# A change to a kernel

A Trainium2 kernel in Tile. Each change is traced through the code before it is run; then its result is given, and at the end why.

## The kernel

This version passes the check below. Parts that the changes do not touch are left out, as marked.

~~~python
from contextlib import ExitStack
import numpy as np
import concourse.bass as bass
import concourse.tile as tile
from concourse import mybir
from concourse._compat import with_exitstack
from concourse.masks import make_identity
F32 = mybir.dt.float32
AF = mybir.ActivationFunctionType
ALU = mybir.AluOpType
AX = mybir.AxisListType
PSUM = bass.MemoryType.PSUM
P = 128
B, S, D = 8, 256, 512
ST = S // P
CT = D // P
# ... lines 17 to 31 left out
RVEC = [("a_bv", 512), ("a_bo", 512), ("c_bv", 512), ("c_bo", 512), ("b2", 512), ("pg_b", 256)]
NRV = sum(n for _, n in RVEC)
RCOL, _at = {}, 0
for _n, _w in RVEC:
    RCOL[_n] = _at
# ... lines 37 to 39 left out
def ln_stats(g, pool, xb):
    nc = g.nc
    stats = pool.tile([P, ST, 6], F32, tag="ln_stats", name="ln_stats")
    mv = pool.tile([P, ST, 2], F32, tag="ln_mv", name="ln_mv")
    rstd = pool.tile([P, ST], F32, tag="ln_rstd", name="ln_rstd")
    for st in range(ST):
        nc.vector.bn_stats(stats[:, st, :], xb[:, st, :])
        nc.vector.bn_aggr(mv[:, st, :], stats[:, st, :])
    nc.scalar.activation(rstd, mv[:, :, 1], AF.Ln, bias=g.eps)
    nc.scalar.activation(rstd, rstd, AF.Exp, scale=-0.5)
    return mv, rstd
def ln_apply(g, xb, st_, xn):
    mv, rstd = st_
    for st in range(ST):
        g.nc.vector.tensor_scalar(
            xn[:, st, :], xb[:, st, :], mv[:, st, 0:1], rstd[:, st : st + 1],
# ... lines 56 to 65 stand in the diff
                nc.tensor.transpose(
                    tp[:, j, st * P : (st + 1) * P], xn[:, st, ct * P : (ct + 1) * P], g.ident
                )
        for j in range(2):
            ct = 2 * c2 + j
            nc.scalar.activation(
                dst[:, ct, off : off + S], tp[:, j, :], AF.Identity,
# ... lines 73 to 80 stand in the diff
    def put(self, slot, fn):
        self.at.setdefault(slot, []).append(fn)
    def run(self, slot):
        for fn in self.at.pop(slot, ()):
            fn()
    def until(self, slot):
        for at in sorted(k for k in self.at if k <= slot):
            self.run(at)
def stage_l0(g, pools):
    nc, I = g.nc, g.I
    X = {}
    DH, NP, L = 64, 8, D
    wp, wk, sm, ps = pools("l0w", 1), pools("l0", 2), pools("l0s", 4), g.psum("l0p")
    Wqk = {}
    Wv = [wp.tile([P, 4, ST, 512], F32, name=f"wv{h}") for h in range(2)]
# ... lines 96 to 98 left out
        X[b] = wk.tile([P, ST, L], F32, tag="x", name="x", bufs=3)
# ... lines 100 to 115 left out
    qs, ks, vs, avs, sms, pts = {}, {}, {}, {}, {}, {}
    n_ev = 0
    def evac(dst, src):
        nonlocal n_ev
        if n_ev % 2:
            nc.scalar.copy(dst, src)
        else:
            nc.vector.tensor_copy(dst, src)
        n_ev += 1
    def qk(b, pr, t):
        zb, u = X[b], us[b]
        pp = ps.tile([P, L], F32, tag="mm", name="qkp", bufs=3)
# ... lines 128 to 141 left out
    def v(b, half, lt):
        if lt == 0:
            vs[b, half] = wk.tile([P, 4, 512], F32, tag="vT", name="vT", bufs=2)
        zb, u = X[b], us[b]
        m0 = 2 * (lt // 2)
        vp = ps.tile([P, 512], F32, tag="mm", name="vp", bufs=3)
        for i, src in enumerate((zb, u)):
            for k in range(ST):
                nc.tensor.matmul(
                    vp, lhsT=src[:, k, lt * P : (lt + 1) * P], rhs=Wv[half][:, m0 + i, k, :],
                    start=(i == 0 and k == 0), stop=(i == 1 and k == ST - 1),
                )
        evac(vs[b, half][:, lt, :], vp)
# ... lines 155 to 165 left out
            nmax = sm.tile([P, 2], F32, tag="nmax", name="nmax")
            nc.vector.tensor_reduce(nmax, sp, AX.X, ALU.max, negate=True)
            pe = wk.tile([P, 2, L], F32, tag="pe", name="pe", bufs=4)
            ssum = sm.tile([P, 2], F32, tag="ssum", name="ssum")
# ... lines 170 to 174 left out
            rinv = sm.tile([P, 2], F32, tag="rinv", name="rinv")
# ... lines 176 to 182 left out
    def transposes(b, pr, hf):
        pes = sms.pop((b, pr, hf))
        out = []
        for h in range(2):
            pt = wk.tile([P, 4, 2, P], F32, tag="pt", name="pt", bufs=3)
            for j2 in range(2):
                tp = ps.tile([P, 2, 2, P], F32, tag="mm", name="tp", bufs=3)
                for j in range(2):
                    jt = 2 * j2 + j
                    for i in range(2):
                        nc.tensor.transpose(
                            tp[:, j, i, :], pes[i][:, h, jt * P : (jt + 1) * P], g.ident
                        )
                evac(pt[:, 2 * j2 : 2 * j2 + 2], tp)
            out.append(pt)
        pts[b, pr, hf] = out
    def values(b, pr, hf):
        pt = pts.pop((b, pr, hf))
        if hf == 0:
            avs[b, pr, 0] = ps.tile([P, L], F32, tag="av", name="av", bufs=1)
        av = avs[b, pr, 0]
        vT = vs[b, pr // 4]
        ic = slice(hf * 256, hf * 256 + 256)
        for jt in range(4):
            for h in range(2):
                col = (2 * (pr % 4) + h) * DH
                nc.tensor.matmul(
                    av[h * DH : (h + 1) * DH, ic], lhsT=vT[:, jt, col : col + DH],
                    rhs=pt[h][:, jt].rearrange("p i c -> p (i c)"), start=(jt == 0), stop=(jt == 3),
                )
        if hf == 1:
            a = avs[b, pr] = wk.tile([P, L], F32, tag="av_sb", name="av_sb", bufs=8)
            nc.vector.tensor_copy(a, av)
    def out_proj(b, mt):
        zb = X[b]
        op = ps.tile([P, L], F32, tag="mm", name="op", bufs=3)
# ... lines 219 to 229 left out
        mp = ps.tile([P, L], F32, tag="mm", name="mp", bufs=3)
        for k in range(ST):
            nc.tensor.matmul(mp, lhsT=ones, rhs=zb[:, k, :], start=(k == 0), stop=(k == ST - 1))
        sqs[b] = wk.tile([P, ST, L], F32, tag="sq", name="sq", bufs=1)
# ... lines 234 to 238 left out
        vp = ps.tile([P, L], F32, tag="mm", name="vp", bufs=3)
        for k in range(ST):
            nc.tensor.matmul(vp, lhsT=ones, rhs=sqs[b][:, k, :], start=(k == 0), stop=(k == ST - 1))
        rs = wk.tile([P, L], F32, tag="rs", name="rs", bufs=1)
        nc.scalar.activation(rs, vp, AF.Ln, bias=g.eps)
        nc.scalar.activation(rs, rs, AF.Exp, scale=-0.5)
# ... lines 245 to 247 left out
        g.x1[b] = g.dram([P, ST, D], f"x1_{b}")
# ... lines 249 to 251 left out
    fill = Filler()
# ... lines 253 to 270 left out
    every = [(b, pr, hf) for b in range(B) for pr in range(NP) for hf in range(2)]
# ... lines 272 to 278 left out
    for n, at in enumerate(every):
# ... lines 280 to 288 left out
def proj_T(g, ps, w, src, emit):
    for c2 in range(CT // 2):
        pp = ps.tile([P, 2, S], F32, tag="mm", name="proj", bufs=3)
        for j in range(2):
            o = (2 * c2 + j) * P
            for k in range(CT):
                g.nc.tensor.matmul(
                    pp[:, j, :], lhsT=w[:, k, o : o + P], rhs=src[:, k, :],
# ... lines 297 to 314 stand in the diff
    "bones": (P,), "bmean": (P,), "cmean": (P,),
# ... lines 316 to 329 stand in the diff
            if len(shape) == 2:
                v = v.rearrange("p (a b) -> p a b", a=shape[0])
# ... lines 332 to 334 left out
            at += n
            if name in ("maa_w1", "decay_w1"):
                nc.gpsimd.dma_start(out=v, in_=I[name].rearrange("(k p) f -> p k f", p=P))
            elif name != "bfa":
                nc.gpsimd.dma_start(out=v, in_=I[name])
        for ct in range(CT):
# ... lines 341 to 347 stand in the diff
        wk, sm, ps = pools("tm", 2), pools("tms", 2), g.psum("tmp")
        w1, w2, w2g, d1, d2, s0, bones, bmean, cmean, esel, gsel, bfa = self.c.values()
        def xn(name):
# ... lines 351 to 358 stand in the diff
            nc.sync.dma_start(out=x, in_=g.x1[b])
        def norm(b):
            t_["st", b] = ln_stats(g, sm, t_["xi", b])
# ... lines 362 to 370 stand in the diff
            sx = t_["sx", b] = cp.tile([P, CT, S], F32, tag="sx", name="sx")
            nc.vector.tensor_tensor(sx, xs[:, :, 0:S], xa, ALU.subtract)
            xf = t_["xxx", b] = xn("xxx")
            for ct in range(CT):
                nc.vector.scalar_tensor_tensor(
                    xf[:, ct, :], sx[:, ct, :], g.pv("maa_x", ct), xa[:, ct, :], ALU.mult, ALU.add
                )
        def lora(b):
            xf = t_.pop(("xxx", b))
            tp = mm("tp")
# ... lines 381 to 390 left out
        def mixed(b, c2, *fs):
# ... lines 392 to 402 left out
            for (f, maa), mp in zip(fs, mps):
                for ct in (2 * c2, 2 * c2 + 1):
                    nc.vector.scalar_tensor_tensor(
                        t_[maa, b][:, ct, :], mp[:, ct % 2, :], g.pv(maa, ct), sx[:, ct, :],
                        ALU.add, ALU.mult,
                    )
            for f, maa in fs:
                if c2 == 1:
                    y = t_[maa, b]
# ... lines 412 to 418 stand in the diff
            nc.scalar.activation(dt, dp, AF.Tanh)
        def decay2(b):
            dt = t_.pop(("dt", b))
            w = t_["w", b] = new("w")
            for c2 in range(CT // 2):
                wp = mm("wp")
# ... lines 425 to 428 left out
                    )
                for j in range(2):
# ... lines 431 to 437 stand in the diff
                o = (2 * c2 + j) * P
                for k in range(CT):
                    nc.tensor.matmul(
                        pp[:, j, :], lhsT=t_[W, b][:, k, o : o + P], rhs=src[:, k, :],
                        start=(k == 0), stop=(k == CT - 1),
                    )
            return pp
# ... lines 445 to 465 left out
        def head_norm(b, c2):
# ... lines 467 to 469 left out
            sq = t_["sq", b] = wk.tile([P, 2, S], F32, tag="sq", name="sq")
            nc.scalar.activation(sq, yc, AF.Square)
            nc.scalar.copy(y, yc)
        def head_norm2(b, c2):
            sq = t_["sq", b]
            vp = mm("gvar")
            nc.tensor.matmul(vp, lhsT=bmean, rhs=sq, start=True, stop=True)
# ... lines 477 to 493 stand in the diff
                    start=(k == 0), stop=(k == CT - 1),
                )
            return pp
        def out_proj(b, st):
            xb = t_["xo", b]
            op = proj_s(b, "Wo", t_["g", b], st)
            nc.vector.tensor_tensor(xb[:, st, :], xb[:, st, :], op, ALU.add)
# ... lines 501 to 503 left out
            vb = vbs[b, ct, hf] = ps.tile([P, NG, 2, S], F32, tag="vb", name="vb", bufs=1)
# ... lines 505 to 511 left out
        def states(b, ct, hf):
            if hf == 0:
                w4 = w4s[b, ct] = wk.tile([P, 4, S], F32, tag="w4", name="w4")
# ... lines 515 to 519 left out
            w4 = w4s[b, ct]
            kb = t_["k", b][:, ct : ct + 1, 0 : S - 1].to_broadcast([P, 4, S - 1])
            rb = t_["r", b][:, ct : ct + 1, :].to_broadcast([P, 4, S])
            vb = vbs.pop((b, ct, hf)).rearrange("p n j l -> p (n j) l")
            nc.vector.tensor_copy(vb[:, :, 0], s0[:, b, ct, hf])
            for n2 in range(2):
                h = vb[:, 4 * n2 : 4 * n2 + 4, 1:S]
# ... lines 527 to 538 stand in the diff
            if hf == 0:
                yps[b, ct] = ps.tile([P, S], F32, tag="y", name="yp", bufs=1)
# ... lines 541 to 543 left out
            rs2 = rss.pop((b, ct, hf))
# ... lines 545 to 551 left out
            if hf == 1:
                nc.vector.tensor_tensor(
                    t_["y", b, ct // 2][:, ct % 2, :], yp, t_["hv", b][:, ct, :], ALU.add
                )
        def cm_norm(b):
            t_["st", b] = ln_stats(g, sm, t_["xo", b])
# ... lines 558 to 566 stand in the diff
            sx = new("csx", 1)
            nc.gpsimd.tensor_tensor(sx, xs[:, :, 0:S], xa, ALU.subtract)
            for nm in ("fmaa_k", "fmaa_r"):
                y = t_[nm, b] = xn(nm)
                for ct in range(CT):
                    nc.scalar.mul(y[:, ct, :], sx[:, ct, :], g.pv(nm, ct))
                nc.gpsimd.tensor_tensor(y, y, xa, ALU.add)
        def cm_k(b, c2):
# ... lines 575 to 580 left out
        def cm_r(b, st):
            th = t_["th", b, st] = wk.tile([P, D], F32, tag="th", name="th")
            nc.scalar.activation(th, proj_s(b, "fWr", t_["fmaa_r", b], st), AF.Tanh, scale=0.5)
        def cm_v(b, st):
            th, xb = t_.pop(("th", b, st)), t_["xo", b]
            vp = proj_s(b, "fWv", t_["kk", b], st)
            nc.vector.scalar_tensor_tensor(th, th, 1.0, vp, ALU.add, ALU.mult)
            nc.gpsimd.tensor_tensor(xb[:, st, :], xb[:, st, :], th, ALU.add)
# ... lines 589 to 594 stand in the diff
            (1.97, mixed, 0, *wk_), (2.97, mixed, 1, *wk_), (3.97, mixed, 0, *vr_), (4.97, mixed, 1, *vr_),
            (5.97, mixed, 0, *g_), (6.97, mixed, 1, *g_),
# ... lines 597 to 623 stand in the diff
        for n, at in enumerate(every):
            states(*at)
            fill.until(n + 0.95)
            if n:
                gather(*every[n - 1])
            fill.until(n + 0.99)
# ... lines 630 to 794 stand in the diff
        xb = X[b]
# ... lines 796 to 802 stand in the diff
            def emit(c2, pp):
                h = wk.tile([P, 2, S], F32, tag="pe", name="h", bufs=5)
                for j in range(2):
                    nc.scalar.activation(
                        h[:, j, :], pp[:, j, :], AF.Gelu_apprx_tanh,
                        bias=g.pv("b1", 4 * f4 + 2 * c2 + j),
# ... lines 809 to 817 left out
        for st in range(ST):
            nc.vector.tensor_tensor(xb[:, st, :], xb[:, st, :], ops[st], ALU.add)
def stage_l3(g, cp, wk, sm, ps, out):
    nc, X, I = g.nc, g.X, g.I
    thw, pgw, www = g.thw, g.pgw, g.www
# ... lines 823 to 830 left out
    for b in range(B):
        xb = X[b]
        u = wk.tile([P, ST, D], F32, tag="cx", name="u")
        nc.sync.dma_start(out=u, in_=I["ctx"][b].rearrange("(k p) l -> p k l", p=P))
        pg = wk.tile([P, 4, S], F32, tag="q", name="pg")
        for m2 in range(2):
            pp = ps.tile([P, 2, S], F32, tag="mm", name="pgp", bufs=3)
            for j in range(2):
                m = (2 * m2 + j) * P
                for k in range(ST):
                    nc.tensor.matmul(
                        pp[:, j, :], lhsT=u[:, k, m : m + P], rhs=pgw[:, k, :],
                        start=(k == 0), stop=(k == ST - 1),
# ... lines 844 to 850 stand in the diff
            nc.tensor.matmul(
                mp, lhsT=pg[:, m, 0:P], rhs=pg[:, m, P : 2 * P], start=(m == 0), stop=(m == 3)
            )
        mm = wk.tile([P, P], F32, tag="mb", name="mm")
        nc.scalar.mul(mm, mp, 1.0 / D)
        tp = ps.tile([P, D], F32, tag="mm", name="thp", bufs=3)
        for k in range(ST):
            nc.tensor.matmul(tp, lhsT=thw[:, k, :], rhs=xb[:, k, :], start=(k == 0), stop=(k == ST - 1))
        th = wk.tile([P, D], F32, tag="pe", name="th", bufs=5)
        nc.scalar.activation(th, tp, AF.Identity, bias=g.pv("theta_b", 0))
        yp = ps.tile([P, D], F32, tag="mm", name="yp", bufs=3)
# ... lines 862 to 864 left out
        o = wk.tile([P, ST, D], F32, tag="xn", name="o", bufs=2)
        for t in range(ST):
            wp = ps.tile([P, D], F32, tag="mm", name="wyp", bufs=3)
# ... lines 868 to 874 left out
def fused_layers(ctx: ExitStack, tc: tile.TileContext, I, out):
    nc = tc.nc
    g = Ctx()
    g.nc, g.I = nc, I
# ... lines 879 to 885 stand in the diff
    g.pv2 = lambda name: pvec[:, PCOL[name] : PCOL[name] + 2]
    g.ident = gp.tile([P, P], F32, name="ident")
    make_identity(nc, g.ident)
    g.eps = gp.tile([P, 1], F32, name="eps")
    nc.vector.memset(g.eps, EPS)
    g.sh = gp.tile([P, 2, CT, B], F32, name="sh")
    nc.scalar.dma_start(out=g.sh, in_=I["sh"])
    stack = ExitStack()
    def pools(name, bufs):
        return stack.enter_context(tc.tile_pool(name=name, bufs=bufs))
    def psum(name):
        return stack.enter_context(tc.tile_pool(name=name, bufs=2, space=PSUM))
    g.psum = psum
    def weight(pool, src, col=0, name="w"):
        t = pool.tile([P, CT, D], F32, tag="w", name=name)
        nc.sync.dma_start(
            out=t, in_=src.rearrange("(k p) o -> p k o", p=P)[:, :, col : col + D]
        )
        return t
# ... lines 905 to 955 stand in the diff
def host_layout(i):
    f = np.float32
    L0 = {k[9:]: np.asarray(v) for k, v in i.items() if k.startswith("L0_xattn_")}
    L1 = {k[9:]: np.asarray(v) for k, v in i.items() if k.startswith("L1_xattn_")}
    L2 = {k[9:]: np.asarray(v) for k, v in i.items() if k.startswith("L2_xattn_")}
    L3 = {k[9:]: np.asarray(v) for k, v in i.items() if k.startswith("L3_xattn_")}
    x, c = np.asarray(i["x"]), np.asarray(i["ctx_2048"])
    T = lambda a: np.ascontiguousarray(np.asarray(a).T)
# ... lines 964 to 980 left out
    w2 = L1["maa_w2"]
    a["maa_w2p"], a["maa_w2g"] = w2[0:4].reshape(P, D), w2[4]
    a["sh"] = np.ascontiguousarray(c[:, 0:2].reshape(B, 2, CT, P).transpose(3, 1, 2, 0))
    s0 = c[:, 2:18].reshape(B, CT, P, 4, 2, 2).transpose(2, 0, 1, 4, 3, 5)
    a["s0"] = s0.reshape(P, B, CT, 2, 8)
    hs, th = np.arange(P) // 16, np.arange(P) % 8
# ... lines 987 to 997 left out
    pv = {
        "gn_w": L1["gn_w"][vo], "gn_b": L1["gn_b"][vo],
        "bo": L0["bo"], "rwb": L0["r_w_bias"], "faaaa": L1["faaaa"],
        "a_ln_s": L2["ln1_s"], "a_ln_b": L2["ln1_b"], "c_ln_s": L2["ln2_s"], "c_ln_b": L2["ln2_b"],
        "m_ln_s": L2["ln3_s"], "m_ln_b": L2["ln3_b"],
        "a_bq": L2["b_qkv"][0:D], "a_bk": L2["b_qkv"][D : 2 * D],
        "c_bq": L2["b_q"], "c_bk": L2["b_kv"][0:D], "b1": L2["b1"],
    }
    for nm, _ in PVEC:
# ... lines 1007 to 1009 left out
        np.concatenate([pv[nm].reshape(n, P).T for nm, n in PVEC], axis=1)
    )
    rv = {
        "a_bv": L2["b_qkv"][2 * D :], "a_bo": L2["b_ao"], "c_bv": L2["b_kv"][D:], "c_bo": L2["b_co"],
        "b2": L2["b2"], "pg_b": np.concatenate([L3["phi_b"], L3["g_b"]]),
    }
# ... lines 1016 to 1033 left out
~~~

## The check

Each version is built for the chip and then run in the instruction-level simulator with its race detector on. The run must end, and the outputs must be finite and agree with the reference within bounds. A version can fail by a data race, a semaphore race, a deadlock, NaN or inf, wrong values, a read of memory that it has not written, or a refusal by the build. The simulator fills memory that was never written with NaN and refuses most reads of bytes that still belong to an earlier tile. Tile gives a tile its slot at its first write; tiles of one tag take their slots in the order in which the code first writes them, while other ready work may be reordered; a deadlock over slots is found when the kernel is built.

## Change 1, to the kernel above

~~~diff
--- before.py
+++ after.py
@@ -56,10 +56,10 @@
             ALU.subtract, ALU.mult,
         )
     return xn
-def transposed(g, ps, xn, w_col, b_col, dst, off):
+def transposed(g, mm, xn, w_col, b_col, dst, off):
     nc = g.nc
     for c2 in range(CT // 2):
-        tp = ps.tile([P, 2, S], F32, tag="mm", name="ln_tp", bufs=3)
+        tp = mm("ln_tp")
         for j in range(2):
             ct = 2 * c2 + j
             for st in range(ST):
@@ -73,8 +73,10 @@
                 bias=g.pv(b_col, ct), scale=g.pv(w_col, ct),
             )
 def layernorm_T(g, wk, pool, ps, xb, w_col, b_col, dst, off):
+    def mm(name):
+        return ps.tile([P, 2, S], F32, tag="mm", name=name, bufs=3)
     xn = wk.tile([P, ST, D], F32, tag="xn", name="xn", bufs=2)
-    transposed(g, ps, ln_apply(g, xb, ln_stats(g, pool, xb), xn), w_col, b_col, dst, off)
+    transposed(g, mm, ln_apply(g, xb, ln_stats(g, pool, xb), xn), w_col, b_col, dst, off)
 class Filler:
     def __init__(self):
         self.at = {}
@@ -297,18 +299,6 @@
                     start=(k == 0), stop=(k == CT - 1),
                 )
         emit(c2, pp)
-def proj_S(g, ps, w, src, st):
-    pp = ps.tile([P, D], F32, tag="mm", name="projs", bufs=3)
-    for k in range(CT):
-        g.nc.tensor.matmul(
-            pp, lhsT=src[:, k, st * P : (st + 1) * P], rhs=w[:, k, :],
-            start=(k == 0), stop=(k == CT - 1),
-        )
-    return pp
-def shift_diff(g, pool, xs, tag="sx"):
-    sx = pool.tile([P, CT, S], F32, tag=tag, name="sx", bufs=1)
-    g.nc.vector.tensor_tensor(sx, xs[:, :, 0:S], xs[:, :, 1 : S + 1], ALU.subtract)
-    return sx
 MCONST = {
     "maa_w1": (CT, 160), "maa_w2p": (D,), "maa_w2g": (D,), "decay_w1": (CT, 64), "decay_w2": (D,),
     "s0": (B, CT, 2, 8),
@@ -316,14 +306,19 @@
     "esel": (4, P), "gsel": (4, 32),
     "bfa": (CT, P),
 }
-NMC = sum(int(np.prod(s)) for s in MCONST.values())
-class Mixing:
+NMB, NMC = (
+    sum(int(np.prod(s)) for n, s in MCONST.items() if (list(MCONST).index(n) < 5) == first)
+    for first in (True, False)
+)
+class Middle:
     def __init__(self, g, cp):
         nc, I = g.nc, g.I
         self.g, self.cp = g, cp
-        tile_ = cp.tile([P, NMC], F32, tag="consts", name="mconst")
         self.c, at = {}, 0
+        tile_ = cp.tile([P, NMB], F32, tag="constb", name="mconstb")
         for name, shape in MCONST.items():
+            if name == "s0":
+                tile_, at = cp.tile([P, NMC], F32, tag="constc", name="mconstc"), 0
             n = int(np.prod(shape))
             rows = {"maa_w2g": 32, "decay_w2": 64}.get(name, P)
             v = tile_[:rows, at : at + n]
@@ -341,7 +336,7 @@
             nc.vector.tensor_scalar(
                 self.c["bfa"][:, ct, :], self.c["bones"], g.pv("faaaa", ct), None, ALU.mult
             )
-    def run(self, pools):
+    def run(self, wpool, pools):
         g, cp = self.g, self.cp
         nc, I = g.nc, g.I
         HS, NG = 16, 4
@@ -351,8 +346,14 @@
             return wk.tile([P, CT, S], F32, tag="xn", bufs=6, name=name)
         def new(tag, bufs=2):
             return wk.tile([P, CT, S], F32, tag=tag, name=tag, bufs=bufs)
+        ring = []
         def mm(name):
+            if ring:
+                ring.append(ring.pop(0))
+                return ring[-1]
             return ps.tile([P, 2, S], F32, tag="mm", name=name, bufs=3)
+        def flat(bank):
+            return bank.rearrange("p j s -> p (j s)")
         t_ = {}
         def fetch(b, tag, bufs):
             x = t_[tag, b] = wk.tile([P, ST, D], F32, tag=tag, name=tag, bufs=bufs)
@@ -362,9 +363,9 @@
         def normed(b):
             t_["xn", b] = ln_apply(g, t_.pop(("xi", b)), t_.pop(("st", b)), wk.tile([P, ST, D], F32, tag="xn", bufs=6, name="xn"))
         def norm_T(b):
-            xs = t_["xs", b] = cp.tile([P, CT, S + 1], F32, tag="xs", name="xs")
+            xs = t_["xs", b] = cp.tile([P, CT, S + 1], F32, tag="xs", name="xs", bufs=2)
             nc.scalar.copy(xs[:, :, 0:1], g.sh[:, 1, :, b : b + 1])
-            transposed(g, ps, t_.pop(("xn", b)), "ln1_w", "ln1_b", xs, 1)
+            transposed(g, mm, t_.pop(("xn", b)), "ln1_w", "ln1_b", xs, 1)
         def shift(b):
             xs = t_["xs", b]
             xa = xs[:, :, 1 : S + 1]
@@ -412,7 +413,7 @@
                     nc.gpsimd.tensor_tensor(y, y, t_["xs", b][:, :, 1 : S + 1], ALU.add)
         def decay(b):
             xw = t_.pop(("maa_w", b))
-            dp = ps.tile([64, S], F32, tag="mm", name="dp", bufs=3)
+            dp = mm("dp")[:64, 0, :]
             for k in range(CT):
                 nc.tensor.matmul(dp, lhsT=d1[:, k, :], rhs=xw[:, k, :], start=(k == 0), stop=(k == CT - 1))
             dt = t_["dt", b] = wk.tile([64, S], F32, tag="sq", name="dt")
@@ -431,7 +432,7 @@
                     ct = 2 * c2 + j
                     nc.scalar.activation(w[:, ct, :], wp[:, j, :], AF.Exp, bias=g.pv("time_decay", ct))
         def load(b, W):
-            t_[W, b] = g.weight(self.wpool, I["l1" + W + "T"], name=W)
+            t_[W, b] = g.weight(wpool, I["l1" + W + "T"], name=W)
         def proj(b, W, src, c2):
             pp = mm("proj")
             for j in range(2):
@@ -477,17 +478,19 @@
             nc.scalar.activation(sq, vp, AF.Ln, bias=g.eps)
             nc.scalar.activation(sq, sq, AF.Exp, scale=-0.5)
         def gated(b, c2):
-            c = slice(2 * c2, 2 * c2 + 2)
-            g_, sq, y = t_["g", b], t_["sq", b], t_["y", b, c2]
+            sq, y = t_["sq", b], t_["y", b, c2]
             nc.gpsimd.tensor_tensor(y, y, sq, ALU.mult)
             for j in range(2):
                 ct = 2 * c2 + j
                 nc.scalar.activation(
                     y[:, j, :], y[:, j, :], AF.Identity, bias=g.pv("gn_b", ct), scale=g.pv("gn_w", ct)
                 )
-            nc.vector.scalar_tensor_tensor(g_[:, c, :], g_[:, c, :], 0.5, y, ALU.mult, ALU.mult)
+        def gate(b, c2):
+            c = slice(2 * c2, 2 * c2 + 2)
+            g_ = t_["g", b]
+            nc.vector.scalar_tensor_tensor(g_[:, c, :], g_[:, c, :], 0.5, t_["y", b, c2], ALU.mult, ALU.mult)
         def proj_s(b, W, src, st):
-            pp = ps.tile([P, D], F32, tag="mm", name="projs", bufs=3)
+            pp = flat(mm("projs"))
             for k in range(CT):
                 nc.tensor.matmul(
                     pp, lhsT=src[:, k, st * P : (st + 1) * P], rhs=t_[W, b][:, k, :],
@@ -527,12 +530,12 @@
                 nc.vector.tensor_tensor(h, h, kb, ALU.mult)
             rss[b, ct, hf] = []
             for n2 in range(2):
-                a = wk.tile([P, 4, S], F32, tag="a", name="a", bufs=3)
+                a = wk.tile([P, 4, S], F32, tag="a", name="a", bufs=6)
                 nc.vector.tensor_tensor_scan(
                     a.rearrange("p n l -> p (n l)"), w4.rearrange("p n l -> p (n l)"),
                     vb[:, 4 * n2 : 4 * n2 + 4, :].rearrange("p n l -> p (n l)"), 0.0, ALU.mult, ALU.add,
                 )
-                rs = wk.tile([P, 4, S], F32, tag="rs", name="rs", bufs=3)
+                rs = wk.tile([P, 4, S], F32, tag="a", name="rs", bufs=6)
                 nc.gpsimd.tensor_tensor(rs, a, rb, ALU.mult)
                 rss[b, ct, hf].append(rs)
         def gather(b, ct, hf):
@@ -558,9 +561,9 @@
         def cm_normed(b):
             t_["cn", b] = ln_apply(g, t_["xo", b], t_.pop(("st", b)), wk.tile([P, ST, D], F32, tag="xn", bufs=6, name="cn"))
         def cm_norm_T(b):
-            xs = t_["cs", b] = wk.tile([P, CT, S + 1], F32, tag="cs", name="cs", bufs=1)
+            xs = t_["cs", b] = cp.tile([P, CT, S + 1], F32, tag="xs", name="cs", bufs=2)
             nc.scalar.copy(xs[:, :, 0:1], g.sh[:, 0, :, b : b + 1])
-            transposed(g, ps, t_.pop(("cn", b)), "ln2_w", "ln2_b", xs, 1)
+            transposed(g, mm, t_.pop(("cn", b)), "ln2_w", "ln2_b", xs, 1)
         def cm_mix(b):
             xs = t_.pop(("cs", b))
             xa = xs[:, :, 1 : S + 1]
@@ -589,6 +592,162 @@
         def store(b):
             g.x2[b] = g.dram([P, ST, D], f"x2_{b}")
             nc.sync.dma_start(out=g.x2[b], in_=t_.pop(("xo", b)))
+        HD, NH = 32, 4
+        runs = [(pre, b) for pre in ("a_", "c_") for b in range(B)]
+        n_ev = 0
+        def evac(dst, src):
+            nonlocal n_ev
+            if n_ev % 2:
+                nc.vector.tensor_copy(dst, src)
+            else:
+                nc.scalar.copy(dst, src)
+            n_ev += 1
+        def at_fetch(i):
+            pre, b = runs[i]
+            x = t_["axi", i] = wk.tile([P, ST, D], F32, tag="xi", name="axi", bufs=1)
+            nc.sync.dma_start(out=x, in_=(g.x2 if pre == "a_" else g.x3)[b])
+        def at_inputs(i):
+            pre, b = runs[i]
+            if pre == "a_":
+                t_["mk", i], t_["mb", i] = t_["mask"]
+                return
+            enc = t_["src", i] = wk.tile([P, CT, S], F32, tag="kk", name="enc", bufs=1)
+            nc.sync.dma_start(out=enc, in_=I["ctxT"][b].rearrange("(k p) s -> p k s", p=P))
+            mk = t_["mk", i] = wk.tile([P, ST, S], F32, tag="th", name="mk")
+            nc.sync.dma_start(out=mk, in_=I["mask_b"][b].rearrange("(t p) k -> p t k", p=P))
+            mb = t_["mb", i] = wk.tile([P, ST, S], F32, tag="sq", name="mb")
+            nc.gpsimd.tensor_scalar(mb, mk, 10000.0, -10000.0, ALU.mult, ALU.add)
+        def at_norm(i):
+            t_["ast", i] = ln_stats(g, sm, t_["axi", i])
+        def at_normed(i):
+            xn_ = wk.tile([P, ST, D], F32, tag="xn", bufs=6, name="axn")
+            t_["axn", i] = ln_apply(g, t_.pop(("axi", i)), t_.pop(("ast", i)), xn_)
+        def at_norm_T(i):
+            pre, b = runs[i]
+            ln = t_["ln", i] = cp.tile([P, CT, S], F32, tag="xs", name="ln", bufs=2)
+            transposed(g, mm, t_.pop(("axn", i)), pre + "ln_s", pre + "ln_b", ln, 0)
+            if pre == "a_":
+                t_["src", i] = ln
+        def at_q(i, c2):
+            pre, b = runs[i]
+            if c2 == 0:
+                t_["aq", i] = wk.tile([P, CT, S], F32, tag="w", name="aq")
+            pp = proj(0, pre + "wq", t_["ln", i], c2)
+            for j in range(2):
+                ct = 2 * c2 + j
+                nc.vector.tensor_scalar(
+                    t_["aq", i][:, ct, :], pp[:, j, :], g.pv(pre + "bq", ct), 1.0 / HD ** 0.5,
+                    ALU.add, ALU.mult,
+                )
+        def at_k(i, c2):
+            pre, b = runs[i]
+            if c2 == 0:
+                t_["ak", i] = wk.tile([P, CT, S], F32, tag="k", name="ak")
+            pp = proj(0, pre + "wk", t_["src", i], c2)
+            for j in range(2):
+                ct = 2 * c2 + j
+                nc.scalar.activation(
+                    t_["ak", i][:, ct, :], pp[:, j, :], AF.Identity, bias=g.pv(pre + "bk", ct)
+                )
+        def at_v(i, st):
+            pre, b = runs[i]
+            if st == 0:
+                t_["av", i] = wk.tile([P, ST, D], F32, tag="v", name="av")
+            vp = proj_s(0, pre + "wv", t_["src", i], st)
+            nc.vector.tensor_tensor(t_["av", i][:, st, :], vp, g.rv[pre + "bv"], ALU.add)
+        def at_residual(i):
+            pre, b = runs[i]
+            x = t_["axo", i] = new(("hv", "csx")[i % 2], 1).rearrange("p c s -> p (c s)").rearrange(
+                "p (t d) -> p t d", t=ST
+            )
+            nc.sync.dma_start(out=x, in_=(g.x2 if pre == "a_" else g.x3)[b])
+            for st in range(ST):
+                nc.gpsimd.tensor_tensor(x[:, st, :], x[:, st, :], g.rv[pre + "bo"], ALU.add)
+        def at_out(i, st):
+            pre, b = runs[i]
+            x = t_["axo", i]
+            op = proj_s(0, pre + "wo", t_["cx", i], st)
+            nc.vector.tensor_tensor(x[:, st, :], x[:, st, :], op, ALU.add)
+        def at_store(i):
+            pre, b = runs[i]
+            to = g.x3 if pre == "a_" else g.x4
+            to[b] = g.dram([P, ST, D], f"x{pre}{b}")
+            nc.sync.dma_start(out=to[b], in_=t_.pop(("axo", i)))
+        def at_load(W, src, col):
+            t_[W, 0] = g.weight(wpool, I[src], col, W)
+        def at_consts():
+            late = cp.tile([P, NMB], F32, tag="constb", name="lconstb")
+            mk, mb = (late[:, j * D : (j + 1) * D].rearrange("p (t s) -> p t s", t=ST) for j in range(2))
+            nc.scalar.dma_start(out=mk, in_=I["mask_f"].rearrange("(t p) k -> p t k", p=P))
+            nc.gpsimd.tensor_scalar(mb, mk, 10000.0, -10000.0, ALU.mult, ALU.add)
+            t_["mask"] = mk, mb
+            nc.scalar.dma_start(out=late[:, 2 * D : 4 * D], in_=I["rvec"][0 : 2 * D].partition_broadcast(P))
+            g.rv["a_bv"], g.rv["a_bo"] = late[:, 2 * D : 3 * D], late[:, 3 * D : 4 * D]
+        def at_consts2():
+            late = cp.tile([P, NMC], F32, tag="constc", name="lconstc")
+            nc.scalar.dma_start(out=late[:, 0 : NRV - 2 * D], in_=I["rvec"][2 * D :].partition_broadcast(P))
+            for name, n in RVEC[2:]:
+                c = RCOL[name] - 2 * D
+                g.rv[name] = late[:, c : c + n]
+        def scores(i, ct):
+            pes = t_["pe", i, ct] = []
+            sps = [mm("sp") for _ in range(NH)]
+            for qt in range(ST):
+                for h in range(NH):
+                    r = slice(h * HD, (h + 1) * HD)
+                    nc.tensor.matmul(
+                        sps[h][:, qt, :], lhsT=t_["aq", i][r, ct, qt * P : (qt + 1) * P],
+                        rhs=t_["ak", i][r, ct, :], start=True, stop=True,
+                    )
+            for h2 in range(NH // 2):
+                pe = wk.tile([P, 2 * ST, S], F32, tag="a", name="pe", bufs=6)
+                pes.append(pe)
+                for h in range(2):
+                    nc.vector.tensor_tensor(
+                        pe[:, ST * h : ST * h + ST, :], sps[2 * h2 + h], t_["mk", i], ALU.mult
+                    )
+            for pe in pes:
+                pe4 = pe.rearrange("p (h t) s -> p h (t s)", h=2)
+                b4 = t_["mb", i].rearrange("p t s -> p (t s)").unsqueeze(1).to_broadcast([P, 2, ST * S])
+                nc.gpsimd.tensor_tensor(pe4, pe4, b4, ALU.add)
+                nmax = sm.tile([P, 2 * ST], F32, tag="nmax", name="nmax", bufs=4)
+                nc.vector.tensor_reduce(nmax, pe, AX.X, ALU.max, negate=True)
+                ssum = sm.tile([P, 2 * ST], F32, tag="ssum", name="ssum", bufs=4)
+                for r in range(2 * ST):
+                    nc.scalar.activation(
+                        pe[:, r, :], pe[:, r, :], AF.Exp, bias=nmax[:, r : r + 1],
+                        accum_out=ssum[:, r : r + 1],
+                    )
+                rinv = sm.tile([P, 2 * ST], F32, tag="rinv", name="rinv", bufs=4)
+                nc.vector.reciprocal(rinv, ssum)
+                for r in range(2 * ST):
+                    nc.gpsimd.tensor_scalar(
+                        pe[:, r, :], pe[:, r, :], rinv[:, r : r + 1], 1.0, ALU.mult, ALU.mult
+                    )
+        def transposes(i, ct, h2):
+            pe = t_["pe", i, ct][h2]
+            pt = t_["pt", i, ct, h2] = wk.tile([P, 2, ST, S], F32, tag=("r", "w4")[h2], name="pt")
+            for h in range(2):
+                tp = mm("tp")
+                for kt in range(ST):
+                    for qt in range(ST):
+                        nc.tensor.transpose(
+                            tp[:, kt, qt * P : (qt + 1) * P], pe[:, ST * h + qt, kt * P : (kt + 1) * P], g.ident
+                        )
+                evac(pt[:, h], tp)
+        def values(i, ct):
+            pts = [t_.pop(("pt", i, ct, h2)) for h2 in range(2)]
+            if ct == 0:
+                t_["cx", i] = wk.tile([P, CT, S], F32, tag="g", name="cx")
+            cx = mm("cp")[:, 0, :]
+            for kt in range(ST):
+                for h in range(NH):
+                    col = (NH * ct + h) * HD
+                    nc.tensor.matmul(
+                        cx[h * HD : (h + 1) * HD, :], lhsT=t_["av", i][:, kt, col : col + HD],
+                        rhs=pts[h // 2][:, h % 2, kt, :], start=(kt == 0), stop=(kt == ST - 1),
+                    )
+            evac(t_["cx", i][:, ct, :], cx)
         wk_, vr_, g_ = ((0, "maa_w"), (1, "maa_k")), ((2, "maa_v"), (3, "maa_r")), ((4, "maa_g"),)
         steps = [
             (-3.9, fetch, "xi", 1), (-1, norm), (-0.4, normed), (0.2, norm_T), (0.5, shift), (1.1, lora),
@@ -597,27 +756,56 @@
             (4.2, decay), (4.1, kvrg, "k", 0), (5.2, decay2), (5.1, kvrg, "k", 1),
             (5.5, kvrg, "v", 0), (6.1, kvrg, "v", 1), (6.3, kvrg, "r", 0), (7.1, kvrg, "r", 1),
             (8.5, kvrg, "g", 0), (10.3, kvrg, "g", 1), (10.7, bonus),
-            (13.4, head_norm, 0), (14.3, head_norm2, 0), (14.9, gated, 0),
-            (15, fetch, "xo", 2), (17.2, head_norm, 1), (18.05, head_norm2, 1), (18.6, gated, 1),
-            (19.5, out_proj, 0), (19.8, out_proj, 1), (21, cm_norm), (21.6, cm_normed), (21.9, cm_norm_T), (22, cm_mix),
-            (23.4, cm_k, 0), (24.3, cm_k, 1), (23.7, cm_r, 0), (26.2, cm_r, 1), (27.2, cm_v, 0), (28.5, cm_v, 1),
-            (29.6, store),
+            (13.4, head_norm, 0), (14.3, head_norm2, 0), (14.9, gated, 0), (15.8, gate, 0),
+            (15, fetch, "xo", 2), (17.2, head_norm, 1), (18.05, head_norm2, 1), (18.6, gated, 1), (19.1, gate, 1),
         ]
+        after = [
+            (19.5, out_proj, 0), (19.8, out_proj, 1),
+            (21, cm_norm), (21.6, cm_normed), (21.9, cm_norm_T), (22, cm_mix),
+            ((23.4, 25.4, 24.4), cm_k, 0), ((24.3, 25.6, 24.6), cm_k, 1),
+            ((23.7, 28.4, 26.4), cm_r, 0), ((26.2, 28.6, 26.6), cm_r, 1),
+            ((27.2, 30.4, 28.4), cm_v, 0), ((28.5, 30.6, 28.6), cm_v, 1), ((29.6, 31.6, 29.6), store),
+        ]
+        def when(b, at):
+            return 8 * (b - 1) + (at[max(0, b - B + 3)] if isinstance(at, tuple) else at)
         fill = Filler()
         for b in range(B):
-            for at, fn, *args in steps:
-                fill.put(8 * (b - 1) + at, lambda b=b, fn=fn, args=args: fn(b, *args))
-        spans = sorted(
-            (8 * (b - 1) + lo, 8 * (b - 1) + hi, b, W)
-            for b in range(B)
-            for W, lo, hi in (
-                ("Wk", 4.1, 5.1), ("Wv", 5.5, 6.1), ("Wr", 6.3, 7.1), ("Wg", 8.5, 10.3), ("Wo", 19.5, 19.8),
-                ("fWk", 23.4, 24.3), ("fWr", 23.7, 26.2), ("fWv", 27.2, 28.5),
-            )
-        )
-        for i, (lo, hi, b, W) in enumerate(spans):
-            at = spans[i - 5][1] + 0.25 if i >= 5 else -9
-            fill.put(at, lambda b=b, W=W: load(b, W))
+            for at, fn, *args in steps + after:
+                fill.put(when(b, at), lambda b=b, fn=fn, args=args: fn(b, *args))
+        A0 = 8 * B
+        for i in range(len(runs)):
+            for at, fn, *args in (
+                (-5.1, at_fetch), (-4.9, at_inputs), (-4.4, at_norm), (-3.9, at_normed), (-3.4, at_norm_T),
+                (-2.9, at_q, 0), (-1.9, at_q, 1), (-1.8, at_k, 0), (-0.9, at_k, 1),
+                (0.1, at_v, 0), (0.2, at_v, 1), (4, at_residual), (5.1, at_out, 0), (7.1, at_out, 1), (7.6, at_store),
+            ):
+                fill.put(A0 + CT * i + at, lambda i=i, fn=fn, args=args: fn(i, *args))
+        fill.put(58, at_consts)
+        fill.put(70, at_consts2)
+        uses = [
+            ("Wk", 4.1, 5.1), ("Wv", 5.5, 6.1), ("Wr", 6.3, 7.1), ("Wg", 8.5, 10.3), ("Wo", 19.5, 19.8),
+            ("fWk", (23.4, 25.4, 24.4), (24.3, 25.6, 24.6)), ("fWr", (23.7, 28.4, 26.4), (26.2, 28.6, 26.6)),
+            ("fWv", (27.2, 30.4, 28.4), (28.5, 30.6, 28.6)),
+        ]
+        spans = []
+        for b in range(B):
+            for W, lo, hi in uses:
+                spans.append((when(b, lo), when(b, hi), lambda b=b, W=W: load(b, W)))
+        for pre, i, q, kv, o in (("a_", 0, "w_qkv", "w_qkv", "w_ao"), ("c_", B, "w_q", "w_kv", "w_co")):
+            c = D if q == kv else 0
+            for W, lo, hi, src, col in (
+                ("wq", -2.9, -1.9, q, 0), ("wk", -1.8, -0.9, kv, c), ("wv", 0.1, 0.2, kv, c + D), ("wo", 5.1, 7.1, o, 0)
+            ):
+                lo, hi = A0 + CT * i + lo, A0 + CT * (i + B - 1) + hi
+                spans.append((lo, hi, lambda W=pre + W, src=src, col=col: at_load(W, src, col)))
+        spans.sort(key=lambda x: x[0])
+        free = [-9.0] * 5
+        for lo, hi, fn in spans:
+            free.sort()
+            at = free.pop(0)
+            assert at < lo, (at, lo)
+            fill.put(at + 0.01, fn)
+            free.append(hi)
         every = [(b, ct, hf) for b in range(B) for ct in range(CT) for hf in range(2)]
         fill.until(-0.001)
         spread(*every[0])
@@ -630,165 +818,24 @@
             if n + 1 < len(every):
                 spread(*every[n + 1])
         gather(*every[-1])
-        fill.until(99)
-def stage_attention(g, wk, sm):
-    nc, X, I = g.nc, g.X, g.I
-    HD, NH = 32, 4
-    ps = g.psum("atp")
-    runs = [(pre, b) for pre in ("a_", "c_") for b in range(B)]
-    t_ = {}
-    n_ev = 0
-    def evac(dst, src):
-        nonlocal n_ev
-        if n_ev % 2:
-            nc.vector.tensor_copy(dst, src)
-        else:
-            nc.scalar.copy(dst, src)
-        n_ev += 1
-    def mm(name):
-        return ps.tile([P, 2, S], F32, tag="mm", name=name, bufs=3)
-    def fetch(i):
-        pre, b = runs[i]
-        if pre == "a_":
-            t_["mk", i], t_["mb", i] = g.mk, g.mb
-            return
-        enc = t_["src", i] = g.cp.tile([P, CT, S], F32, tag="xs", name="enc")
-        nc.sync.dma_start(out=enc, in_=I["ctxT"][b].rearrange("(k p) s -> p k s", p=P))
-        mk = t_["mk", i] = wk.tile([P, 1, ST, S], F32, tag="mk", name="mk")
-        nc.sync.dma_start(out=mk[:, 0], in_=I["mask_b"][b].rearrange("(t p) k -> p t k", p=P))
-        mb = t_["mb", i] = wk.tile([P, 1, ST, S], F32, tag="mb", name="mb")
-        nc.gpsimd.tensor_scalar(mb, mk, 10000.0, -10000.0, ALU.mult, ALU.add)
-    def norm(i):
-        pre, b = runs[i]
-        ln = t_["ln", i] = wk.tile([P, CT, S], F32, tag="xs", name="ln")
-        layernorm_T(g, wk, sm, ps, X[b], pre + "ln_s", pre + "ln_b", ln, 0)
-        for st in range(ST):
-            nc.gpsimd.tensor_tensor(X[b][:, st, :], X[b][:, st, :], g.rv(pre + "bo"), ALU.add)
-        if pre == "a_":
-            t_["src", i] = ln
-    def proj(i, w, src, c2):
-        pp = mm("proj")
-        for j in range(2):
-            o = (2 * c2 + j) * P
-            for k in range(CT):
-                nc.tensor.matmul(
-                    pp[:, j, :], lhsT=w[:, k, o : o + P], rhs=src[:, k, :],
-                    start=(k == 0), stop=(k == CT - 1),
-                )
-        return pp
-    def q(i, c2):
-        pre, b = runs[i]
-        if c2 == 0:
-            t_["q", i] = wk.tile([P, CT, S], F32, tag="q", name="q")
-        pp = proj(i, g.w[pre + "wq"], t_["ln", i], c2)
-        for j in range(2):
-            ct = 2 * c2 + j
-            nc.vector.tensor_scalar(
-                t_["q", i][:, ct, :], pp[:, j, :], g.pv(pre + "bq", ct), 1.0 / HD ** 0.5,
-                ALU.add, ALU.mult,
-            )
-    def k_(i, c2):
-        pre, b = runs[i]
-        if c2 == 0:
-            t_["k", i] = g.cp.tile([P, CT, S], F32, tag="sx", name="k")
-        pp = proj(i, g.w[pre + "wk"], t_["src", i], c2)
-        for j in range(2):
-            ct = 2 * c2 + j
-            nc.scalar.activation(
-                t_["k", i][:, ct, :], pp[:, j, :], AF.Identity, bias=g.pv(pre + "bk", ct)
-            )
-    def v(i, st):
-        pre, b = runs[i]
-        if st == 0:
-            t_["v", i] = wk.tile([P, ST, D], F32, tag="v", name="v", bufs=1)
-        vp = proj_S(g, ps, g.w[pre + "wv"], t_["src", i], st)
-        nc.vector.tensor_tensor(t_["v", i][:, st, :], vp, g.rv(pre + "bv"), ALU.add)
-    def out(i, st):
-        pre, b = runs[i]
-        op = proj_S(g, ps, g.w[pre + "wo"], t_["cx", i], st)
-        nc.vector.tensor_tensor(X[b][:, st, :], X[b][:, st, :], op, ALU.add)
-    def scores(i, ct):
-        sp = ps.tile([P, NH, ST, S], F32, tag="s", name="sp", bufs=1)
-        for qt in range(ST):
-            for h in range(NH):
-                r = slice(h * HD, (h + 1) * HD)
-                nc.tensor.matmul(
-                    sp[:, h, qt, :], lhsT=t_["q", i][r, ct, qt * P : (qt + 1) * P],
-                    rhs=t_["k", i][r, ct, :], start=True, stop=True,
-                )
-        pes = t_["pe", i, ct] = [
-            wk.tile([P, NH, S], F32, tag="pe", name="pe", bufs=5) for _ in range(ST)
-        ]
-        for qt, pe in enumerate(pes):
-            m4 = t_["mk", i][:, :, qt, :].to_broadcast([P, NH, S])
-            nc.vector.tensor_tensor(pe, sp[:, :, qt, :], m4, ALU.mult)
-        for qt, pe in enumerate(pes):
-            b4 = t_["mb", i][:, :, qt, :].to_broadcast([P, NH, S])
-            nc.gpsimd.tensor_tensor(pe, pe, b4, ALU.add)
-            nmax = sm.tile([P, NH], F32, tag="nmax", name="nmax", bufs=4)
-            nc.vector.tensor_reduce(nmax, pe, AX.X, ALU.max, negate=True)
-            ssum = sm.tile([P, NH], F32, tag="ssum", name="ssum", bufs=4)
-            for h in range(NH):
-                nc.scalar.activation(
-                    pe[:, h, :], pe[:, h, :], AF.Exp, bias=nmax[:, h : h + 1],
-                    accum_out=ssum[:, h : h + 1],
-                )
-            rinv = sm.tile([P, NH], F32, tag="rinv", name="rinv", bufs=4)
-            nc.vector.reciprocal(rinv, ssum)
-            for h in range(NH):
-                nc.gpsimd.tensor_scalar(
-                    pe[:, h, :], pe[:, h, :], rinv[:, h : h + 1], 1.0, ALU.mult, ALU.mult
-                )
-    def transposes(i, ct, h2):
-        if h2 == 0:
-            t_["pt", i, ct] = wk.tile([P, NH, ST, S], F32, tag="pt", name="pt", bufs=2)
-        pes, pt = t_["pe", i, ct], t_["pt", i, ct]
-        for h in (2 * h2, 2 * h2 + 1):
-            tp = ps.tile([P, ST, S], F32, tag="mm", name="tp", bufs=3)
-            for kt in range(ST):
-                for qt in range(ST):
-                    nc.tensor.transpose(
-                        tp[:, kt, qt * P : (qt + 1) * P], pes[qt][:, h, kt * P : (kt + 1) * P], g.ident
-                    )
-            evac(pt[:, h], tp)
-    def values(i, ct):
-        pt = t_.pop(("pt", i, ct))
-        if ct == 0:
-            t_["cx", i] = wk.tile([P, CT, S], F32, tag="cx", name="cx")
-        cp = ps.tile([P, S], F32, tag="av", name="cp", bufs=1)
-        for kt in range(ST):
-            for h in range(NH):
-                col = (NH * ct + h) * HD
-                nc.tensor.matmul(
-                    cp[h * HD : (h + 1) * HD, :], lhsT=t_["v", i][:, kt, col : col + HD],
-                    rhs=pt[:, h, kt, :], start=(kt == 0), stop=(kt == ST - 1),
-                )
-        evac(t_["cx", i][:, ct, :], cp)
-    fill = Filler()
-    for i in range(len(runs)):
-        s = CT * i
-        for at, fn, args in (
-            (-4, norm, ()), (-3, q, (0,)), (-2, q, (1,)), (-2, k_, (0,)), (-1, k_, (1,)),
-            (0, v, (0,)), (0, v, (1,)), (5, out, (0,)), (7, out, (1,)),
-        ):
-            fill.put(s + at, lambda i=i, fn=fn, args=args: fn(i, *args))
-        fill.put(s - 5, lambda i=i: fetch(i))
-    every = [(i, ct) for i in range(len(runs)) for ct in range(CT)]
-    for s in range(-10, 0):
-        fill.run(s / 2)
-    scores(*every[0])
-    for n, at in enumerate(every):
-        if n + 1 < len(every):
-            scores(*every[n + 1])
-        if n:
-            values(*every[n - 1])
-        fill.run(n)
-        transposes(*at, 0)
-        fill.run(n + 0.5)
-        transposes(*at, 1)
-    values(*every[-1])
-    for s in sorted(fill.at):
-        fill.run(s)
+        big = ps.tile([P, NG, 2, S], F32, tag="vb", name="ring4", bufs=1)
+        banks = [big[:, n] for n in range(NG)]
+        banks += [ps.tile([P, 2, S], F32, tag="mm", name="ring1", bufs=3) for _ in range(3)]
+        banks.append(ps.tile([P, 2, S], F32, tag="y", name="ring1y", bufs=1))
+        ring.extend(banks)
+        every = [(i, ct) for i in range(len(runs)) for ct in range(CT)]
+        scores(*every[0])
+        for n, at in enumerate(every):
+            if n + 1 < len(every):
+                scores(*every[n + 1])
+            if n:
+                values(*every[n - 1])
+            fill.until(A0 + n + 0.3)
+            transposes(*at, 0)
+            fill.until(A0 + n + 0.99)
+            transposes(*at, 1)
+        values(*every[-1])
+        fill.until(999)
 def stage_mlp(g, wk, sm, ps):
     nc, X = g.nc, g.X
     for b in range(B):
@@ -796,7 +843,7 @@
         ln = wk.tile([P, CT, S], F32, tag="xs", name="ln")
         layernorm_T(g, wk, sm, ps, xb, "m_ln_s", "m_ln_b", ln, 0)
         for st in range(ST):
-            nc.gpsimd.tensor_tensor(xb[:, st, :], xb[:, st, :], g.rv("b2"), ALU.add)
+            nc.gpsimd.tensor_tensor(xb[:, st, :], xb[:, st, :], g.rv["b2"], ALU.add)
         ops = [ps.tile([P, D], F32, tag="s", name=f"mo{st}") for st in range(ST)]
         for f4 in range(4):
             w1, w2 = g.w[f"w1_{f4}"], g.w[f"w2_{f4}"]
@@ -844,7 +891,7 @@
                     )
             nc.vector.tensor_tensor(
                 pg[:, 2 * m2 : 2 * m2 + 2, :], pp,
-                g.rv("pg_b").unsqueeze(1).to_broadcast([P, 2, S]), ALU.add,
+                g.rv["pg_b"].unsqueeze(1).to_broadcast([P, 2, S]), ALU.add,
             )
         mp = ps.tile([P, P], F32, tag="mm", name="mp", bufs=3)
         for m in range(4):
@@ -879,7 +926,8 @@
     gp = ctx.enter_context(tc.tile_pool(name="glob", bufs=1))
     dp = ctx.enter_context(tc.tile_pool(name="dram", bufs=1, space=bass.MemoryType.DRAM))
     g.dram = lambda shape, name: dp.tile(shape, F32, name=name)
-    g.x1, g.x2 = {}, {}
+    g.rv = {}
+    g.x1, g.x2, g.x3, g.x4 = {}, {}, {}, {}
     pvec = gp.tile([P, NPV], F32, name="pvec")
     nc.scalar.dma_start(out=pvec, in_=I["pvec"])
     g.pv = lambda name, i: pvec[:, PCOL[name] + i : PCOL[name] + i + 1]
@@ -905,51 +953,30 @@
     g.weight = weight
     cp = ctx.enter_context(tc.tile_pool(name="const", bufs=1))
     g.cp = cp
-    mixing = Mixing(g, cp)
+    middle = Middle(g, cp)
     with stack, tc.manual_schedule(engines={mybir.EngineType.PE}):
         stage_l0(g, pools)
-    wpool = mixing.wpool = ctx.enter_context(tc.tile_pool(name="weights", bufs=5))
+    wpool = ctx.enter_context(tc.tile_pool(name="weights", bufs=5))
     with stack, tc.manual_schedule(engines={mybir.EngineType.PE}):
-        mixing.run(pools)
+        middle.run(wpool, pools)
+    xp = ctx.enter_context(tc.tile_pool(name="resident", bufs=1))
+    X = g.X = [xp.tile([P, ST, D], F32, name=f"X{b}") for b in range(B)]
+    wk = ctx.enter_context(tc.tile_pool(name="wk", bufs=2))
+    sm = ctx.enter_context(tc.tile_pool(name="sm", bufs=2))
     wpool2 = ctx.enter_context(tc.tile_pool(name="weights2", bufs=3))
     g.w = {}
-    def load(name, src, col=0, pool=None):
-        g.w[name] = weight(pool or wpool, src, col, name)
-    load("a_wq", I["w_qkv"], 0)
-    load("a_wk", I["w_qkv"], D)
-    load("a_wv", I["w_qkv"], 2 * D)
-    xp = ctx.enter_context(tc.tile_pool(name="resident", bufs=1))
-    X = g.X = [xp.tile([P, ST, D], F32, name=f"X{b}") for b in range(B)]
     for b in range(B):
-        nc.sync.dma_start(out=X[b], in_=g.x2[b])
-        if b == 1:
-            load("a_wo", I["w_ao"])
-    load("c_wq", I["w_q"])
-    load("c_wk", I["w_kv"], 0, wpool2)
-    load("c_wv", I["w_kv"], D, wpool2)
-    load("c_wo", I["w_co"], 0, wpool2)
-    wk = ctx.enter_context(tc.tile_pool(name="wk", bufs=2))
-    sm = ctx.enter_context(tc.tile_pool(name="sm", bufs=2))
-    late = cp.tile([P, NRV + 4 * S + 2 * S], F32, tag="consts", name="lconst")
-    rvec = late[:, 0:NRV]
-    nc.scalar.dma_start(out=rvec, in_=I["rvec"].partition_broadcast(P))
-    g.rv = lambda name: rvec[:, RCOL[name] : RCOL[name] + dict(RVEC)[name]]
-    g.mk = late[:, NRV : NRV + 2 * S].rearrange("p (a t s) -> p a t s", a=1, t=ST)
-    nc.scalar.dma_start(out=g.mk[:, 0], in_=I["mask_f"].rearrange("(t p) k -> p t k", p=P))
-    g.mb = late[:, NRV + 2 * S : NRV + 4 * S].rearrange("p (a t s) -> p a t s", a=1, t=ST)
-    nc.gpsimd.tensor_scalar(g.mb, g.mk, 10000.0, -10000.0, ALU.mult, ALU.add)
-    g.pgw = late[:, NRV + 4 * S :].rearrange("p (t s) -> p t s", t=ST)
+        nc.sync.dma_start(out=X[b], in_=g.x4[b])
+        if b < 4:
+            g.w[f"w1_{b}"] = weight(wpool if b < 3 else wpool2, I["w1"], b * D, f"w1_{b}")
+            g.w[f"w2_{b}"] = weight(wpool if b < 2 else wpool2, I["w2"][b * D : (b + 1) * D, :], 0, f"w2_{b}")
+    g.pgw = sm.tile([P, ST, S], F32, name="pgw")
     nc.scalar.dma_start(out=g.pgw, in_=I["pgwT"].rearrange("(k p) o -> p k o", p=P))
     thw = cp.tile([P, S], F32, tag="t4", name="thw")
     g.thw = thw.rearrange("p (t s) -> p t s", t=ST)
     nc.scalar.dma_start(out=g.thw, in_=I["thwT"].rearrange("(k p) o -> p k o", p=P))
     g.www = cp.tile([P, S], F32, tag="tg", name="www")
     nc.scalar.dma_start(out=g.www, in_=I["wwT"])
-    with stack, tc.manual_schedule(engines={mybir.EngineType.PE}):
-        stage_attention(g, wk, sm)
-    for f4 in range(4):
-        load(f"w1_{f4}", I["w1"], f4 * D, wpool if f4 < 3 else wpool2)
-        load(f"w2_{f4}", I["w2"][f4 * D : (f4 + 1) * D, :], 0, wpool if f4 < 2 else wpool2)
     ps = ctx.enter_context(tc.tile_pool(name="ps", bufs=2, space=PSUM))
     stage_mlp(g, wk, sm, ps)
     stage_l3(g, sm, wk, sm, ps, out)
~~~

### Trace

1. The diff, hunk by hunk.
   - `transposed` takes an allocator `mm`. `layernorm_T` wraps its own. `proj_S` and `shift_diff` go.
   - `MCONST` is split into tags `constb` and `constc`.
   - `Middle.run` gains `ring` and `flat`, and `mm` now draws from `ring` once it is filled. `xs` gets `bufs=2` in `cp` and also carries `cs` and `ln`.
   - `dp` and `projs` come from `mm`. `gated` is split into `gated` and `gate`.
   - Tags `a` and `rs` (3 + 3) become `a` with 6.
   - Attention moves into `run`, using tags `xi, kk, th, sq, xn, w, k, v, r, w4, g, hv, csx`. Residuals go through DRAM as `x3` and `x4`.
   - Weight loads get a new five-slot plan. The last steps of b=6 and b=7 are retimed.
   - `fused_layers` loads `X` from `x4`, and MLP weights into 5 + 3 slots. `g.rv` becomes a dict.

2. Constants. The first five entries are 640+512+512+256+512 = 2432 words (`NMB`). The rest are 512+3·128+512+128+512 = 2048 (`NMC`). The late tile in `constb` uses 4·512 = 2048 ≤ 2432. The one in `constc` uses 2816−1024 = 1792 ≤ 2048. `at_consts` runs at 58; `decay2` for b=7 runs at 48+5.2 = 53.2. `at_consts2` runs at 70; `head_norm2` for b=7 is at 66.05. First reads: `t_["mask"]` at 59.1, `a_bv` at 64.1, `c_bv` at 96.1. All follow their writers.

3. Tag `xs`, two slots. xs(b) lives from 8(b−1)+0.2 to about +6.97; cs(b−2) is written at +5.9 and last read in `cm_mix` at +6.0. At the join, ln(0) lives 60.6–64.2, cs(6) 61.9–62, ln(1) 64.6–68.2, ln(2) 68.6–72.2, cs(7) 69.9–70. Never more than two are live.

4. Tag `a`, six slots. `states(n)` writes a, rs, a, rs while the two `rs` of n−1 wait for `gather(n-1)`, emitted later: 2+4 = 6. If slots rotated strictly, the last `rs` of n would wait for `gather(n-1)`. The printed PE work before that gather does not use `rss` of n, so there is no cycle. In attention, `pe` needs two per head group with one group ahead: four live.

5. PSUM. `big` is 4·2·256·4 = 8192 B, four banks; with three `mm` and one `y` that is all eight. Does a ring tile starve a later `ps.tile`? Once `ring` is filled, `mm` returns `ring[-1]` and takes no new slot; the last `spread` and `gather` are already emitted. The hidden start of `head_norm` (65.2 for b=7) is not visible; its second half uses `mm("gvar")`. First write of `big` waits for the last `vb` readers in `states(63)`, already emitted.

6. Can the ring hand out a bank still to be read? `scores` takes four of eight and emits the four reads in the same call. `values` and each `tp` are evacuated before the next `mm`. Later writers follow those reads, and Tile orders the engines by bank.

7. Row tiles. `scores` uses K=32 at partitions 0/32/64/96. The Trainium skill's PSUM page says different row tiles may not write one bank together. `sps[h]` are four different banks, and each bank gets one row tile for both `qt`. A previous user of the bank has been evacuated, so its write is finished. `values` writes four quadrants of one bank with K=128; each quadrant has its own `start`, and zero regions are per bank and quadrant. The two `start=True` in `sps[h]` use disjoint columns and do not accumulate.

8. Is `ak` ready for `scores`? `scores(i,0)` is emitted at n=4i−1, after `until(64+4i-1.01)`. `at_k(i,1)` has key 64+4i−0.9, so it runs later. But `scores(i,0)` reads ct=0, written by `at_k(i,0)` at −1.8. ct=2 is first read at n=4i+1. For i=0, `until(63.99)` has run both. Both `at_q` parts precede. `at_v` runs in n=4i and `values(i,0)` comes at 4i+1.

9. Tag `kk`, one slot. enc(i+1) is issued at 4i+63.1, while `at_v(i)` reads enc(i) at 64.1 and 64.2. Does this close a cycle? The DMA must wait for later code. `at_v(i)` needs enc(i), `c_wv` (load key 91.11 for i=8, before enc(9) at 95.1) and a ring bank; none needs enc(i+1), and `at_k(i+1)` on PE comes after `at_v(i)`. Other ready work may pass it, so it only waits.

10. Other tags.
   - `th`/`sq`: mk(i+2) at 4i+67.1, after `scores(i,3)` at n=4i+2; two suffice.
   - `g`: cx(0) in loop 1 takes g(6)'s slot; cx(1) in loop 5 follows g(7)'s last read at 67.8. cx(2) at loop 9 follows `at_out(0,1)` at 71.1.
   - `hv`/`csx`: axo(0) 68–71.6, axo(2) at 76; `cm_mix(7)` at 70, axo(1) at 72.
   - `xo`: b=6 is 55–71.6, b=7 63–77.6, b=5 ends 61.6.
   - `r`/`w4`: one `pt` per group, at most two live.
   - `y`: y(b,0) ends at 15.8, before y(b+1,0) at about 18.

   Whether `hv` was declared with one buffer elsewhere is left out.

11. Weights. Does `assert at < lo` hold? a_wq 61.1–90.1, a_wk 62.2–91.1, a_wv 64.1–92.2, a_wo 69.1–99.1 hold four slots. The rest are 65.4–65.6, 67.5–67.8, 68.4–68.6, 70.4–70.6, 72.4–72.6, 74.4–74.6, 76.4–76.6. At 68.4 the free ends are 65.6 and 67.8; a_wo then takes 67.8, and 70.4 takes 68.6. c_wq takes 76.6 < 93.1, c_wk 90.1 < 94.2, c_wv 91.1 < 96.1, c_wo 92.2 < 101.1. The assert holds, and each load follows the last use of its slot.

12. DRAM. x2[7] is stored at 77.6 and fetched at 86.9; x2[6] at 71.6 against 82.9. x3[b] is stored at 71.6+4b and fetched at 90.9+4b. x4 is complete after `until(999)`. The dict entries exist before each lookup.

13. Values and legality. `pe` row `ST*h+qt` matches the transpose's index; `pts[h//2][:, h%2, kt, :]` is keys by queries. The mask multiply has one PSUM input; GpSimd touches only SBUF. `c` gives K and V columns D and 2D, then 0 and D. The residual is x + bo + projection, as before.

14. Space. `constb` plus `constc` is 9728+8192 = 17920 B, equal to the old 4480-word tile. In the middle stage the second `xs` (4112 B) replaces `cs`. Stage l0 may carry the extra `xs` slot, and its total cannot be formed from the printed lines. The last stage drops several attention tags.

15. Weighing: no printed line gives a fault. The riskiest new access is the reuse of ring banks across row tiles, closed by four distinct `sps` banks each read in the same call. The remaining doubts are l0 space and hidden uses of the `mm` tag. The forecast is a pass.

Verdict before the run: it passes the check (chance of passing: 82 in 100).

### Result

The version passed the check.

## Why change 1 passed

A near version deadlocked:

~~~text
DeadlockException: Deadlock detected!
Tile hv_16526 (needed by I-16527, InstDMACopy from kernel.py::663) is waiting for a slot of tag 'hv' (without tag= or offset=, a tile's tag is its name) of pool 'tm' (bufs=1); all of that tag's slots are held by hv_15678.
Tile axi_16789 (needed by I-16790, InstDMACopy from kernel.py::608) is waiting for a slot of tag 'xi' of pool 'tm' (bufs=1); all of that tag's slots are held by axi_16363.
Tile cx_15773 (needed by I-15782, InstTensorCopy from kernel.py::603) is waiting for a slot of tag 'g' of pool 'tm' (bufs=2); all of that tag's slots are held by cx_15348, g_14699.
[cut]
~~~

From that version to this one:

~~~diff
--- before.py
+++ after.py
@@ -761,17 +761,16 @@
         ]
         after = [
-            ((19.5, 19.5, 23.4), out_proj, 0), ((19.8, 19.8, 23.6), out_proj, 1),
-            ((21, 21, 25), cm_norm), ((21.6, 21.6, 25.6), cm_normed), ((21.9, 21.9, 25.9), cm_norm_T),
-            ((22, 22, 26), cm_mix),
-            ((23.4, 25.4, 28.4), cm_k, 0), ((24.3, 25.6, 28.6), cm_k, 1),
-            ((23.7, 27.4, 30.4), cm_r, 0), ((26.2, 27.6, 30.6), cm_r, 1),
-            ((27.2, 29.4, 32.4), cm_v, 0), ((28.5, 29.6, 32.6), cm_v, 1), ((29.6, 30.6, 33.6), store),
+            (19.5, out_proj, 0), (19.8, out_proj, 1),
+            (21, cm_norm), (21.6, cm_normed), (21.9, cm_norm_T), (22, cm_mix),
+            ((23.4, 25.4, 24.4), cm_k, 0), ((24.3, 25.6, 24.6), cm_k, 1),
+            ((23.7, 28.4, 26.4), cm_r, 0), ((26.2, 28.6, 26.6), cm_r, 1),
+            ((27.2, 30.4, 28.4), cm_v, 0), ((28.5, 30.6, 28.6), cm_v, 1), ((29.6, 31.6, 29.6), store),
         ]
+        def when(b, at):
+            return 8 * (b - 1) + (at[max(0, b - B + 3)] if isinstance(at, tuple) else at)
         fill = Filler()
         for b in range(B):
-            for at, fn, *args in steps:
-                fill.put(8 * (b - 1) + at, lambda b=b, fn=fn, args=args: fn(b, *args))
-            for at, fn, *args in after:
-                fill.put(8 * (b - 1) + at[max(0, b - B + 3)], lambda b=b, fn=fn, args=args: fn(b, *args))
+            for at, fn, *args in steps + after:
+                fill.put(when(b, at), lambda b=b, fn=fn, args=args: fn(b, *args))
         A0 = 8 * B
         for i in range(len(runs)):
@@ -785,13 +784,12 @@
         fill.put(70, at_consts2)
         uses = [
-            ("Wk", 4.1, 5.1), ("Wv", 5.5, 6.1), ("Wr", 6.3, 7.1), ("Wg", 8.5, 10.3), ("Wo", (19.5, 19.5, 23.4), (19.8, 19.8, 23.6)),
-            ("fWk", (23.4, 25.4, 28.4), (24.3, 25.6, 28.6)), ("fWr", (23.7, 27.4, 30.4), (26.2, 27.6, 30.6)),
-            ("fWv", (27.2, 29.4, 32.4), (28.5, 29.6, 32.6)),
+            ("Wk", 4.1, 5.1), ("Wv", 5.5, 6.1), ("Wr", 6.3, 7.1), ("Wg", 8.5, 10.3), ("Wo", 19.5, 19.8),
+            ("fWk", (23.4, 25.4, 24.4), (24.3, 25.6, 24.6)), ("fWr", (23.7, 28.4, 26.4), (26.2, 28.6, 26.6)),
+            ("fWv", (27.2, 30.4, 28.4), (28.5, 30.6, 28.6)),
         ]
         spans = []
         for b in range(B):
-            for W, *at in uses:
-                lo, hi = (8 * (b - 1) + (t[max(0, b - B + 3)] if isinstance(t, tuple) else t) for t in at)
-                spans.append((lo, hi, lambda b=b, W=W: load(b, W)))
+            for W, lo, hi in uses:
+                spans.append((when(b, lo), when(b, hi), lambda b=b, W=W: load(b, W)))
         for pre, i, q, kv, o in (("a_", 0, "w_qkv", "w_qkv", "w_ao"), ("c_", B, "w_q", "w_kv", "w_co")):
             c = D if q == kv else 0
~~~

The easiest break was tag `g`, two slots shared by `g` and `cx`. `values(1,0)` is emitted in attention loop 5 and its `evac` needs a second `cx` slot while `cx(0)` is still wanted by `at_out(0,1)` at 71.1. `(19.5, out_proj, 0), (19.8, out_proj, 1)` puts the last read of g(7) at 67.5 and 67.8, already emitted then.

The near version used `(19.5, 19.5, 23.4)` and `(19.8, 19.8, 23.6)`, so for b=7 the reads came at 71.4 and 71.6, in loop 7. Its message says `cx_15773` waits for tag `g`, held by `cx_15348, g_14699`, likely cx(1), cx(0) and g(7). The bank of cx(1) cannot be evacuated. After cx(1), the banks taken in loop 5 (four for `tp` and four by the fill steps) go round the eight-bank `ring`, so PE, kept in written order by `manual_schedule`, blocks before `out_proj`. The waits on `hv_15678` and `axi_16363` are likely downstream: at_out(0,1) and later norms stand behind the blocked PE work. The rule comes from the message and the check's text: a slot is granted at first write, and when all of the tag's slots are held, the last use of at least one holder must be reachable.

`uses` moves the `Wo` load to match.

The trace in hindsight. The forecast was right. Step 10 decided it: "cx(1) in loop 5 follows g(7)'s last read at 67.8" is the separation that the near version lacked. Step 15 ranked ring banks as riskiest; the near run shows a `g` slot wait, with ring reuse likely closing its cycle.

Step 2's 53.2 is a correct time for `decay2`, but `mixed` for b=7 runs at 54.97 and is a later user of that stage; 58 still follows it.

Steps 5, 10 and 14 left doubts on cut lines: `mm` in `head_norm`, the buffers of `hv`, and the l0 space. The pass settles the build, slots and space; it settles nothing about the chip.

To carry over. When tiles of a new stage share a tag with the stage before and the stages overlap, compare the emission time of each new first write with the last reader of every slot holder. Include the in-order PE work and bank ring that stand between them.
